# A change to a kernel

A Trainium2 kernel in raw Bass. Each change is traced through the code before it is run; then its result is given, and at the end why.

## The inputs

The reference program's inputs, by name, type and shape:

~~~text
x: float32 [3327, 512]
adj: int32 [3327, 3327]
L0_gnn_w_self: float32 [512, 512]
L0_gnn_w_neigh: float32 [512, 512]
L1_gnn_W: float32 [512, 512]
L1_gnn_a: float32 [256, 1]
L2_gnn_W_lin: float32 [512, 512]
L2_gnn_attn_w: float32 [128]
L3_gnn_W_self: float32 [512, 512]
L3_gnn_b_self: float32 [512]
L3_gnn_W_nb: float32 [512, 512]
L3_gnn_b_nb: float32 [512]
L3_gnn_W_comb: float32 [1024, 512]
L3_gnn_b_comb: float32 [512]
~~~

## The kernel

This version passes the check below. Parts that the changes do not touch are left out, as marked.

~~~python
import concourse.bass as bass
from concourse import mybir
from contextlib import ExitStack
P = 128
N, D = 3327, 512
T = (N + P - 1) // P
NP = T * P
TAIL = N - (T - 1) * P
SPLIT = 120
K = D // P
HALF = NP // 2
CT = 4
CW = CT * P
NCH = (T + CT - 1) // CT
# ... lines 15 to 24 left out
AX = mybir.AxisListType
class Chain:
    def __init__(self, eng, sem, per_step=0, step=0):
        self.eng, self.sem, self.at, self.per, self.n = eng, sem, step * per_step, per_step, 0
# ... lines 29 to 34 left out
def warm(t):
    return not isinstance(t, int) or t >= 2
def in_pairs(eng, n, body):
    body(0, 0)
    body(1, 1)
    last = n - 2 + n % 2 if n % 2 == 0 else n - 1
    with eng.Fori(2, last - 1, 2) as t:
        body(t, 0)
        body(t + 1, 1)
    for t in range(last, n):
        body(t, t % 2)
# ... lines 46 to 64 left out
def weights_block(nc, w, scr, ident, ones):
    with ExitStack() as ctx:
        def sb(name, shape, dt=F32):
            return ctx.enter_context(nc.sbuf_tensor("w_" + name, shape, dt))
        def sem(name):
            return ctx.enter_context(nc.semaphore("w_" + name))
# ... lines 71 to 90 left out
        block = ctx.enter_context(nc.Block())
# ... lines 92 to 117 left out
        def _(pool):
            pc = Chain(pool, pool_chain)
            pc(nc.gpsimd.memset(ident[:], 0.0))
            pc(nc.gpsimd.affine_select(out=ident[:], in_=ident[:], compare_op=ALU.not_equal, fill=1.0,
                                       base=0, pattern=[[-1, P]], channel_multiplier=1))
            nc.gpsimd.memset(ones[:], 1.0).then_inc(consts, 1)
# ... lines 124 to 185 left out
def layer0_block(nc, x, adj, w, scr, ident, adjT, h, scores, degree, hmean, ones):
    H, d = 4, 128
    with ExitStack() as ctx:
        def sb(name, shape, dt=F32):
            return ctx.enter_context(nc.sbuf_tensor("l0_" + name, shape, dt))
        def pb(name, shape, dt=F32):
            return ctx.enter_context(nc.psum_tensor("l0_" + name, shape, dt))
        def sem(name):
            return ctx.enter_context(nc.semaphore("l0_" + name))
# ... lines 195 to 197 left out
        avec = sb("avec", [P, 2 * d])
# ... lines 199 to 202 left out
        xin = [sb(f"xin{i}", [P, D]) for i in range(2)]
        xT = sb("xT", [P, K, P])
# ... lines 205 to 218 left out
        p_x, p_y, p_x1, p_h = pb("px", [P, D]), pb("py", [P, D]), pb("px1", [P, D]), pb("ph", [P, D])
        prod = pb("prod", [P, 2 * D])
        consts_in, x0_in, sum_done, prod_ready, score_done = (
            sem("consts_in"), sem("x0_in"), sem("sum_done"), sem("prod_ready"), sem("score_done"))
        pads_zero, last_pad = sem("pads_zero"), sem("last_pad")
        rows_in = [sem(f"rows_in{i}") for i in range(2)]
        x_in = [sem(f"x_in{i}") for i in range(2)]
        ident_ready, chain = sem("ident_ready"), sem("chain")
        conv_done, tp_done, cols_ready = sem("conv_done"), sem("tp_done"), sem("cols_ready")
        px_done, xT_ready, y_done = sem("px_done"), sem("xT_ready"), sem("y_done")
        s_ready, y_read, res_done, var_ready, std_ready, x1_ready = (
            sem("s_ready"), sem("y_read"), sem("res_done"), sem("var_ready"), sem("std_ready"), sem("x1_ready"))
        px1_done, x1T_ready, h_done, h_ready = sem("px1_done"), sem("x1T_ready"), sem("h_done"), sem("h_ready")
# ... lines 232 to 235 left out
        x_t = x[0:(T - 1) * P, :].rearrange("(t p) c -> t p c", p=P)
        x1_t = scr["x1"].rearrange("(t p) c -> t p c", p=P)
        tail = (T - 1) * P
        block = ctx.enter_context(nc.Block())
        @block.sync
        def _(sp):
# ... lines 242 to 246 left out
            def body(t, b):
                edge = isinstance(t, int) and t == T - 1
                for hf in range(2):
                    width = HALF if hf == 0 else N - HALF
                    at = slice(hf * HALF, hf * HALF + width)
                    if not (isinstance(t, int) and t == 0):
                        sp.wait_ge(rows_free[hf], 2 * t)
                    if edge:
                        sp.wait_ge(last_pad, hf + 1)
                        for lo, hi in ((0, SPLIT), (SPLIT, TAIL)):
                            sp.dma_start(rows[hf][lo:hi, 0:width],
                                         adj[tail + lo:tail + hi, at]).then_inc(rows_in[hf], 16)
                    else:
                        sp.dma_start(rows[hf][:, 0:width], adj_t[t, :, at]).then_inc(rows_in[hf], 16)
                if exists(t - 1):
                    features(t - 1, 1 - b)
            def features(t, b):
                if warm(t):
                    sp.wait_ge(res_done, t - 1)
                if isinstance(t, int) and t == T - 1:
                    sp.wait_ge(last_pad, 3)
                    for lo, hi in ((0, SPLIT), (SPLIT, TAIL)):
                        sp.dma_start(xin[b][lo:hi, :], x[tail + lo:tail + hi, :]).then_inc(x_in[b], 16)
                else:
                    sp.dma_start(xin[b][:], x_t[t]).then_inc(x_in[b], 16)
# ... lines 272 to 274 left out
        def _(pool):
# ... lines 276 to 279 left out
            def late(t, b):
                pool.wait_ge(x1_ready, t + 1)
                pool.dma_start(x1_t[t], x1[b][:]).then_inc(x1_stored[b], 16)
                pool.wait_ge(h_ready, t + 1)
# ... lines 284 to 286 left out
            def body(t, b):
                if not (isinstance(t, int) and t == 0):
                    late(t - 1, 1 - b)
# ... lines 290 to 294 left out
        def _(pe):
            pe.wait_ge(consts_in, 64)
# ... lines 297 to 307 left out
            def transpose0(t, b):
                pe.wait_ge(x_in[b], 8 * (t - b) + 16 + (16 if isinstance(t, int) and t == T - 1 else 0))
                if not (isinstance(t, int) and t == 0):
                    pe.wait_ge(xT_ready, t)
                for k in range(K):
                    last = nc.tensor.transpose(p_x[:, k * P:(k + 1) * P], xin[b][:, k * P:(k + 1) * P], ident[:])
                last.then_inc(px_done, 1)
            def project0(t):
                pe.wait_ge(xT_ready, t + 1)
# ... lines 317 to 328 left out
            def project1(t):
                pe.wait_ge(x1T_ready, t + 1)
                if not (isinstance(t, int) and t == 0):
                    pe.wait_ge(h_ready, t)
                for k in range(K):
                    last = nc.tensor.matmul(p_h[:], x1T[:, k, :], w1[:, k, :], start=(k == 0), stop=(k == K - 1))
                last.then_inc(h_done, 1)
            def body(j, b):
                if exists(j + 1):
                    columns(j + 1, 0)
                if exists(j - 1):
                    transpose1(j - 1, 1 - b)
                if exists(j):
                    project0(j)
                if exists(j + 1):
                    columns(j + 1, 1)
                    transpose0(j + 1, 1 - b)
                if exists(j - 1):
                    project1(j - 1)
# ... lines 348 to 351 left out
        def _(act):
# ... lines 353 to 372 left out
            def turned0(t):
                act.wait_ge(px_done, t + 1)
                if not (isinstance(t, int) and t == 0):
                    act.wait_ge(y_done, t)
                nc.scalar.copy(xT[:].rearrange("p k c -> p (k c)"), p_x[:]).then_inc(xT_ready, 1)
            def turned1(t):
                act.wait_ge(px1_done, t + 1)
                if not (isinstance(t, int) and t == 0):
                    act.wait_ge(h_done, t)
                nc.scalar.copy(x1T[:].rearrange("p k c -> p (k c)"), p_x1[:]).then_inc(x1T_ready, 1)
# ... lines 383 to 385 left out
            def projected(t):
                act.wait_ge(h_done, t + 1)
                nc.scalar.copy(h[:, t, :, 0:d], p_h[:].rearrange("p (h d) -> p h d", d=d)).then_inc(h_ready, 1)
            def body(j, b):
# ... lines 390 to 411 left out
        def _(dve):
            nc.vector.tensor_copy(identb[:], ident[:]).then_inc(ident_ready, 1)
            def sums(t, hf):
# ... lines 415 to 419 left out
                for k in range(2):
                    if k == 1:
                        dve.wait_ge(sum_done, 4 * t + 2 * hf + 1)
                    nc.vector.scalar_tensor_tensor(
                        out=prod[:, 0:HALF // 2], in0=rows[hf][:, k * HALF // 2:(k + 1) * HALF // 2], scalar=1.0,
                        in1=x0row[:, (2 * hf + k) * HALF // 2:(2 * hf + k + 1) * HALF // 2],
                        op0=ALU.mult, op1=ALU.mult, accum_out=s4[:, 2 * hf + k:2 * hf + k + 1]).then_inc(sum_done, 1)
# ... lines 427 to 431 left out
            def degrees(t, b):
# ... lines 433 to 437 left out
                nc.vector.scalar_tensor_tensor(out=s[b][:], in0=degree[:, bass.ds(t, 1)], scalar=1.0, in1=s1[:],
                                               op0=ALU.min, op1=ALU.mult).then_inc(s_ready, 1)
                dve.wait_ge(s_ready, 2 * t + 2)
            def head_scores(t):
                dve.wait_ge(h_ready, t + 1)
                for k in range(2):
                    nc.vector.tensor_tensor(prod[:, k * D:(k + 1) * D].rearrange("p (h d) -> p h d", d=d),
                                            h[:, t, :, 0:d],
                                            avec[:, k * d:(k + 1) * d].unsqueeze(1).to_broadcast([P, H, d]),
                                            ALU.mult).then_inc(prod_ready, 1)
                dve.wait_ge(prod_ready, 2 * t + 2)
                nc.vector.reduce_sum(scores[:, t, 0:2 * H], prod[:].rearrange("p (h d) -> p h d", d=d),
                                     AX.X).then_inc(score_done, 1)
                dve.wait_ge(score_done, t + 1)
            def norm(t, b):
# ... lines 453 to 459 left out
                if first:
                    dve.wait_ge(consts_in, 64)
                nc.vector.scalar_tensor_tensor(out=res[:], in0=nrow[:], scalar=s[b][:], in1=p_y[:],
                                               op0=ALU.mult, op1=ALU.add).then_inc(y_read, 1)
# ... lines 464 to 472 left out
            def scale(t, b):
# ... lines 474 to 477 left out
                nc.vector.tensor_scalar(x1[b][:], res[:], mv[:, 0:1], rstd[:], ALU.subtract,
                                        ALU.mult).then_inc(x1_ready, 1)
            def body(j, b):
                if exists(j + 2):
                    sums(j + 2, 0)
                if exists(j - 2):
                    head_scores(j - 2)
                if exists(j + 2):
                    sums(j + 2, 1)
                if exists(j):
                    norm(j, b)
                if exists(j + 2):
                    degrees(j + 2, b)
                if exists(j):
                    scale(j, b)
                if isinstance(j, int) and j == T - 3:
                    nc.vector.memset(xin[1][96:P, :], 0.0).then_inc(last_pad, 1)
            skewed(dve, body)
            head_scores(T - 1)
class Attention:
    def __init__(self, nc, ctx, tag, H, x_old, x_new, rho_rows, ident, h, scores, extra, mean):
        self.nc, self.ctx, self.tag, self.H, self.d = nc, ctx, tag, H, D // H
        self.ident, self.h, self.scores, self.extra, self.mean = ident, h, scores, extra, mean
        self.rho_rows = rho_rows
        self.x_in_t = x_old.rearrange("(t p) c -> t p c", p=P)
        self.x_out_t = x_new.rearrange("(t p) c -> t p c", p=P)
        self.parts = [(i, min(P, H * T - i)) for i in range(0, H * T, P)]
        sb, sem = self.sb, self.sem
# ... lines 506 to 508 left out
        self.xin = [sb(f"xin{i}", [P, D]) for i in range(2)]
# ... lines 510 to 518 left out
        self.x_in = [sem(f"x_in{i}") for i in range(2)]
        self.x_out = [sem(f"x_out{i}") for i in range(2)]
# ... lines 521 to 524 left out
    def sb(self, name, shape, dt=F32):
        return self.ctx.enter_context(self.nc.sbuf_tensor(self.tag + name, shape, dt))
    def sem(self, name):
        return self.ctx.enter_context(self.nc.semaphore(self.tag + name))
    def vector_factors(self, dve):
        nc, H, scores = self.nc, self.H, self.scores
# ... lines 531 to 535 left out
        nc.vector.reduce_max(self.smax[:], sj.rearrange("p t h -> p h t"), AX.X).then_inc(self.smax_ready, 1)
# ... lines 537 to 548 left out
    def tensor_rho(self, pe, bank):
        pe.wait_ge(self.exps_ready, 3)
        flat = self.rho[:].rearrange("p h t -> p (h t)")
        for i, (r0, n) in enumerate(self.parts):
            self.nc.tensor.transpose(bank[0:n, i * P:(i + 1) * P], flat[:, r0:r0 + n],
                                     self.ident[:]).then_inc(self.rhoT_done, 1)
# ... lines 555 to 560 left out
    def scalar_exps(self, act):
        nc, H, scores = self.nc, self.H, self.scores
        act.wait_ge(self.args_ready, 1)
        nc.scalar.activation(self.qj[:], scores[:, :, H:2 * H], ACT.Exp, scale=SLOPE - 1.0).then_inc(self.exps_ready, 1)
        nc.scalar.activation(self.rho[:].rearrange("p h t -> p t h"), scores[:, :, 0:H], ACT.Exp).then_inc(self.exps_ready, 1)
        nc.scalar.activation(self.Bj[:], scores[:, :, H:2 * H], ACT.Exp).then_inc(self.exps_ready, 1)
        act.wait_ge(self.const_ready, 1)
    def pool_scale(self, pool):
        nc, H, d, h = self.nc, self.H, self.d, self.h
# ... lines 570 to 573 left out
        def scale(t, b):
            nc.gpsimd.tensor_tensor(h[:, t, :, :], h[:, t, :, :],
                                    self.Bj[:, t, :].unsqueeze(2).to_broadcast([P, H, d + 1]),
                                    ALU.mult).then_inc(self.hB_ready, 1)
# ... lines 578 to 580 left out
        nc, H, d = self.nc, self.H, self.d
# ... lines 582 to 590 left out
    def pool_tile(self, pool, att, c, i):
        nc, H, d, z, e, rl = self.nc, self.H, self.d, self.z, self.e, self.rl
# ... lines 593 to 598 left out
        if self.mean is not None:
            nc.gpsimd.tensor_tensor(e[:], self.mean[:], self.extra[:, bass.ds(n, 1)].to_broadcast([P, D]),
                                    ALU.mult).then_inc(self.z_ready, 1)
# ... lines 602 to 604 left out
            pool.wait_ge(self.x_in[b], 8 * (n - b) + 16)
# ... lines 606 to 608 left out
        else:
            ins.then_inc(self.z_ready, 1)
            pool.wait_ge(self.z_ready, n + 1)
            pool.wait_ge(self.x_in[b], 8 * (n - b) + 16)
# ... lines 613 to 615 left out
    def scalar_tile(self, act, c, i):
        nc, z, e, rl = self.nc, self.z, self.e, self.rl
        n, b = CT * c + i, i % 2
        x = self.xin[b]
        link = Chain(act, self.act_chain, 4, n)
        if not (isinstance(n, int) and n < 2):
            act.wait_ge(self.x_out[b], 8 * (n - b))
        act.dma_start(x[:], self.x_in_t[n]).then_inc(self.x_in[b], 16)
# ... lines 624 to 634 left out
                             scale=1.0 / D).then_inc(self.var_ready, 1)
        act.wait_ge(self.rstd_ready, n + 1)
        link(nc.scalar.activation(self.shift[:], self.nm[:], ACT.Identity, scale=self.rstd[:]))
        nc.scalar.activation(x[:], x[:], ACT.Identity, bias=self.shift[:], scale=self.rstd[:]).then_inc(self.tile_done, 1)
        act.wait_ge(self.tile_done, n + 1)
        act.dma_start(self.x_out_t[n], x[:]).then_inc(self.x_out[b], 16)
        link.done()
    def stored(self, act):
        for b in range(2):
# ... lines 644 to 650 stand in the diff
    with ExitStack() as ctx:
        A = Attention(nc, ctx, "a1_", H, scr["x1"], scr["x2"], scr["rho"], ident, h, scores, empty, hmean)
        wgt = [A.sb(f"wgt{i}", [P, CW]) for i in range(W)]
        rho_b = [A.sb(f"rho_b{i}", [P, CW]) for i in range(2)]
        att = [A.sb(f"att{i}", [P, CT, H, d + 1]) for i in range(2)]
        acc = [[ctx.enter_context(nc.psum_tensor(f"a1_acc{s}_{k}", [P, D], F32)) for k in range(2)]
               for s in range(2)]
# ... lines 658 to 666 stand in the diff
                for head in range(H):
                    if not (isinstance(c, int) and c == 0 and head < 2):
                        sp.wait_ge(w_ready, T * (H * c + head - 1))
                    sp.dma_start(rho_b[head % 2][:, 0:w * P],
                                 scr["rho"][bass.ds(head * T + CT * c, w), :].rearrange("a b -> (a b)")
# ... lines 672 to 677 stand in the diff
            A.vector_factors(dve)
            A.vector_rho(dve, p_rho)
            def chunk(c, cb):
                w = chunk_tiles(c) * P
                for head in range(H):
                    dve.wait_ge(rho_in[head % 2], 32 * c + 16 * (head // 2) + 16)
                    def step(j, b):
                        b = (b + T * head) % W
                        n = T * (H * c + head) + j
                        dve.wait_ge(w_free, n + 1)
                        nc.vector.scalar_tensor_tensor(
                            out=wgt[b][:, 0:w], in0=rho_b[head % 2][:, 0:w],
                            scalar=A.qj[:, bass.ds(j, 1), head],
                            in1=adjT[:, bass.ds(j, 1), bass.ds(CW * c, w)].rearrange("p a c -> p (a c)"),
# ... lines 692 to 697 stand in the diff
            def chunk(c, cb):
                w = chunk_tiles(c)
                for head in range(H):
                    bank = acc[head % 2]
                    def step(j, b):
                        b = (b + T * head) % W
                        n = T * (H * c + head) + j
                        pe.wait_ge(w_ready, n + 1)
                        first, end = isinstance(j, int) and j == 0, isinstance(j, int) and j == T - 1
                        if isinstance(c, int) and c == 0 and head == 0:
                            pe.wait_ge(A.hB_ready, j + 1)
                        if first and not (isinstance(c, int) and c == 0 and head < 2):
                            pe.wait_ge(att_ready, H * c + head - 1)
                        for m, (i0, cnt) in enumerate(banks):
                            for i in range(i0, min(i0 + cnt, w)):
                                last = nc.tensor.matmul(
                                    bank[m][:, (i - i0) * (d + 1):(i - i0 + 1) * (d + 1)],
                                    wgt[b][:, i * P:(i + 1) * P],
                                    h[:, bass.ds(j, 1), head, :].rearrange("p a c -> p (a c)"),
                                    start=first and i == i0, stop=end, skip_group_check=True)
# ... lines 718 to 723 stand in the diff
            def chunk(c, cb):
                pool.wait_ge(att_ready, H * c + H)
                A.pool_denominators(pool, att[cb], c)
                for i in range(chunk_tiles(c)):
                    A.pool_tile(pool, att[cb], c, i)
            in_pairs(pool, NCH, chunk)
        @block.scalar
        def _(act):
            A.scalar_exps(act)
            def chunk(c, cb):
                w = chunk_tiles(c)
                for head in range(H):
                    act.wait_ge(w_free, W + T * (H * c + head + 1))
                    for m, (i0, cnt) in enumerate(banks):
                        cnt = min(i0 + cnt, w) - i0
                        if cnt > 0:
                            last = nc.scalar.copy(att[cb][:, i0:i0 + cnt, head, :],
                                                  acc[head % 2][m][:, 0:cnt * (d + 1)].rearrange("p (n c) -> p n c", c=d + 1))
                    last.then_inc(att_ready, 1)
                    if not (isinstance(c, int) and c == 0):
                        A.scalar_tile(act, c - 1, head)
# ... lines 745 to 750 stand in the diff
    Q = 4
    with ExitStack() as ctx:
        A = Attention(nc, ctx, "a2_", H, scr["x2"], scr["x3"], scr["rho"], ident, h, scores, padrow, None)
        wgt = [A.sb(f"wgt{i}", [P, Q, CW]) for i in range(2)]
        rho_b = [A.sb(f"rho_b{i}", [P, Q, CW]) for i in range(2)]
        att = A.sb("att", [P, CT, H, d + 1])
        sums = A.sb("sums", [P, 3, CW])
        acc = [[ctx.enter_context(nc.psum_tensor(f"a2_acc{s}_{k}", [P, CW], F32)) for k in range(3)]
               for s in range(2)]
        back = [ctx.enter_context(nc.psum_tensor(f"a2_back{i}", [P, CW], F32)) for i in range(2)]
        rho_in = [A.sem(f"rho_in{i}") for i in range(2)]
        w_ready, w_used, sums_ready, back_done, att_ready = (
            A.sem("w_ready"), A.sem("w_used"), A.sem("sums_ready"), A.sem("back_done"), A.sem("att_ready"))
        block = ctx.enter_context(nc.Block())
        @block.sync
        def _(sp):
            A.sync_rho(sp)
            by_head = scr["rho"].rearrange("(h t) p -> h (t p)", h=H)
            def chunk(c, cb):
                w = chunk_tiles(c) * P
                for q in range(2):
                    if not (isinstance(c, int) and c == 0):
                        sp.wait_ge(w_ready, 2 * T * (2 * c + q - 1))
                    sp.dma_start(rho_b[q][:, :, 0:w],
                                 by_head[q * Q:(q + 1) * Q, bass.ds(CW * c, w)].partition_broadcast(P)
                                 ).then_inc(rho_in[q], 16)
            for c in range(NCH):
                chunk(c, c % 2)
# ... lines 779 to 801 left out
        def _(pe):
            A.tensor_rho(pe, back[0])
            def transposes(c, q, i):
                per, at = 2 * CT * c + chunk_tiles(c) * q + i, i % 2
                if not (isinstance(per, int) and per < 2):
                    pe.wait_ge(att_ready, per - 1)
                for k in range(3):
                    last = nc.tensor.transpose(back[at][:, k * P:(k + 1) * P],
                                               sums[:, k, i * P:(i + 1) * P], ident[:])
                last.then_inc(back_done, 1)
            def unit(c, q):
                w = chunk_tiles(c) * P
                for j in range(T):
                    n = T * (2 * c + q) + j
                    pe.wait_ge(w_ready, 2 * n + 1)
                    if isinstance(c, int) and c == 0 and q == 0:
                        pe.wait_ge(A.hB_ready, j + 1)
# ... lines 819 to 851 left out
            pe.wait_ge(sums_ready, 2 * NCH)
# ... lines 853 to 855 left out
        def _(pool):
            A.pool_scale(pool)
            def chunk(c, cb):
                pool.wait_ge(att_ready, 2 * CT * c + 2 * chunk_tiles(c))
                A.pool_denominators(pool, att, c)
                for i in range(chunk_tiles(c)):
                    A.pool_tile(pool, att, c, i)
            in_pairs(pool, NCH, chunk)
        @block.scalar
        def _(act):
            A.scalar_exps(act)
            def copy_out(c, q):
                w = chunk_tiles(c)
                act.wait_ge(w_used, T * (2 * c + q + 1))
                if not (isinstance(c, int) and c == 0 and q == 0):
                    act.wait_ge(back_done, 2 * CT * c + w * q)
                for k in range(3):
                    last = nc.scalar.copy(sums[:, k, 0:w * P], acc[q][k][:, 0:w * P])
                last.then_inc(sums_ready, 1)
                if q == 0 and not (isinstance(c, int) and c == 0):
                    act.wait_ge(A.r_ready, CT * c)
                for i in range(w):
                    act.wait_ge(back_done, 2 * CT * c + w * q + i + 1)
                    nc.scalar.copy(att[:, i, q * Q:(q + 1) * Q, 0:d],
                                   back[i % 2][:, 0:2 * P].rearrange("p (h d) -> p h d", d=d))
                    nc.scalar.copy(att[:, i, q * Q:(q + 1) * Q, d],
                                   back[i % 2][:, 2 * P:3 * P].rearrange("p (h d) -> p h d", d=32)[:, :, 0]
                                   ).then_inc(att_ready, 1)
            def chunk(c, cb):
                copy_out(c, 0)
                copy_out(c, 1)
                for i in range(chunk_tiles(c)):
# ... lines 888 to 979 stand in the diff
            return ctx.enter_context(nc.semaphore("l3_" + name))
        x_t = scr["x3"].rearrange("(t p) c -> t p c", p=P)
        z_t = scr["z"].rearrange("(t p) c -> t p c", p=P)
        consts_in, w_nb_in, px_done, xT_ready, zmm_done, z_ready, ymm_done, hi_ready, lo_ready = (
            sem("consts_in"), sem("w_nb_in"), sem("px_done"), sem("xT_ready"), sem("zmm_done"),
            sem("z_ready"), sem("ymm_done"), sem("hi_ready"), sem("lo_ready"))
        x_in, z_out, xT_out, xT_in = ([sem(f"{n}{i}") for i in range(2)]
                                      for n in ("x_in", "z_out", "xT_out", "xT_in"))
        c2 = ExitStack()
        w_nb = c2.enter_context(nc.sbuf_tensor("l3_w_nb", [P, K, D], F32, side="right"))
        xT2 = [c2.enter_context(nc.sbuf_tensor(f"l3_xT2_{i}", [P, K, P], F32, side="right")) for i in range(2)]
        with ExitStack() as c1:
            def sb1(name, shape):
                return c1.enter_context(nc.sbuf_tensor("l3_" + name, shape, F32))
            def pb1(name):
                return [c1.enter_context(nc.psum_tensor(f"l3_{name}{i}", [P, D], F32)) for i in range(2)]
            xin, zt = [sb1(f"xin{i}", [P, D]) for i in range(2)], [sb1(f"zt{i}", [P, D]) for i in range(2)]
            xT = [sb1(f"xT{i}", [P, K, P]) for i in range(2)]
            bias, w_self = sb1("bias", [P, D]), sb1("w_self", [P, K, D])
            p_x, p_z = pb1("px"), pb1("pz")
            block = c1.enter_context(nc.Block())
            @block.sync
            def _(sp):
                sp.dma_start(w_self[:], scr["fold"][0]).then_inc(consts_in, 16)
                sp.dma_start(bias[:], scr["bias"]).then_inc(consts_in, 16)
                def load_x(t, b):
                    if warm(t):
                        sp.wait_ge(px_done, t - 1)
                    sp.dma_start(xin[b][:], x_t[t]).then_inc(x_in[b], 16)
                    if isinstance(t, int) and t == 1:
                        sp.dma_start(w_nb[:], scr["fold"][1]).then_inc(w_nb_in, 16)
                    if warm(t):
                        store_xT(t - 2, b)
                def store_xT(t, b):
                    sp.wait_ge(xT_ready, t + 1)
                    sp.dma_start(scr["x3T"][t], xT[b][:]).then_inc(xT_out[b], 16)
# ... lines 1016 to 1018 left out
                for t in range(2):
                    sp.wait_ge(xT_out[t], 16)
                    sp.dma_start(xT2[t][:], scr["x3T"][t]).then_inc(xT_in[t], 16)
            @block.gpsimd
            def _(pool):
                def store(t, b):
                    pool.wait_ge(z_ready, t + 1)
                    pool.dma_start(z_t[t], zt[b][:]).then_inc(z_out[b], 16)
                in_pairs(pool, T, store)
                for b in range(2):
                    pool.wait_ge(z_out[b], 16 * (T // 2))
                    pool.wait_ge(xT_out[b], 16 * (T // 2))
            @block.tensor
            def _(pe):
                pe.wait_ge(consts_in, 32)
                def transposes(t, b):
                    pe.wait_ge(x_in[b], 8 * (t - b) + 16)
                    if warm(t):
                        pe.wait_ge(xT_ready, t - 1)
                    for k in range(K):
                        last = nc.tensor.transpose(p_x[b][:, k * P:(k + 1) * P], xin[b][:, k * P:(k + 1) * P], ident[:])
                    last.then_inc(px_done, 1)
                def project_z(t, b):
                    pe.wait_ge(xT_ready, t + 1)
# ... lines 1043 to 1048 left out
                def body(t, b):
                    transposes(t, b)
                    if not (isinstance(t, int) and t == 0):
                        project_z(t - 1, 1 - b)
# ... lines 1053 to 1055 left out
            def _(act):
                def turned(t, b):
                    act.wait_ge(px_done, t + 1)
                    if warm(t):
                        act.wait_ge(zmm_done, t - 1)
                        act.wait_ge(xT_out[b], 8 * (t - b))
                    nc.scalar.copy(xT[b][:].rearrange("p k c -> p (k c)"), p_x[b][:]).then_inc(xT_ready, 1)
                in_pairs(act, T, turned)
            @block.vector
            def _(dve):
                dve.wait_ge(consts_in, 32)
                def add_bias(t, b):
                    dve.wait_ge(zmm_done, t + 1)
                    if warm(t):
                        dve.wait_ge(z_out[b], 8 * (t - b))
                    nc.vector.tensor_tensor(zt[b][:], p_z[b][:], bias[:], ALU.add).then_inc(z_ready, 1)
                in_pairs(dve, T, add_bias)
        parts = ctx.enter_context(nc.sbuf_tensor("l3_parts", [P, T, 2, D], F32R))
        with c2:
            p_y = [c2.enter_context(nc.psum_tensor(f"l3_py{i}", [P, D], F32)) for i in range(2)]
            block = c2.enter_context(nc.Block())
            @block.sync
            def _(sp):
                with sp.Fori(2, T - 1, 2) as t:
                    for b in range(2):
                        sp.wait_ge(ymm_done, t + b - 1)
                        sp.dma_start(xT2[b][:], scr["x3T"][t + b]).then_inc(xT_in[b], 16)
            @block.tensor
            def _(pe):
                def project_y(t, b):
                    if isinstance(t, int) and t == 0:
                        pe.wait_ge(w_nb_in, 16)
                    pe.wait_ge(xT_in[b], 8 * (t - b) + 16)
                    if warm(t):
                        pe.wait_ge(lo_ready, t - 1)
                    for k in range(K):
                        last = nc.tensor.matmul(p_y[b][:], xT2[b][:, k, :], w_nb[:, k, :],
                                                start=(k == 0), stop=(k == K - 1))
                    last.then_inc(ymm_done, 1)
                in_pairs(pe, T, project_y)
            @block.scalar
            def _(act):
                def high(t, b):
                    act.wait_ge(ymm_done, t + 1)
                    nc.scalar.copy(parts[:, t, 0, :], p_y[b][:]).then_inc(hi_ready, 1)
                in_pairs(act, T, high)
            @block.vector
            def _(dve):
                def low(t, b):
                    dve.wait_ge(hi_ready, t + 1)
                    nc.vector.tensor_tensor(parts[:, t, 1, :], p_y[b][:], parts[:, t, 0, :].bitcast(F32),
                                            ALU.subtract).then_inc(lo_ready, 1)
                in_pairs(dve, T, low)
        def sb(name, shape, dt=F32):
            return ctx.enter_context(nc.sbuf_tensor("l3_" + name, shape, dt))
        C = 4
        cols = [sb(f"cols{i}", [P, CW], F32R) for i in range(C)]
        xin = [sb(f"xres{i}", [P, D]) for i in range(2)]
# ... lines 1114 to 1128 left out
        block = ctx.enter_context(nc.Block())
        @block.sync
        def _(sp):
            def load(t, b):
                if warm(t):
                    sp.wait_ge(o_out[b], 8 * (t - b))
                sp.dma_start(xin[b][:], x_t[t]).then_inc(in_[b], 16)
                sp.dma_start(zin[b][:], z_t[t]).then_inc(in_[b], 16)
            def store(t, b):
                sp.wait_ge(o_ready, t + 1)
                if isinstance(t, int) and t == T - 1:
                    for lo, hi in ((0, SPLIT), (SPLIT, TAIL)):
                        sp.dma_start(out[tail + lo:tail + hi, :], zin[b][lo:hi, :]).then_inc(o_out[b], 16)
                else:
                    sp.dma_start(out_t[t], zin[b][:]).then_inc(o_out[b], 16)
            def body(t, b):
                if warm(t):
                    store(t - 2, b)
                load(t, b)
# ... lines 1148 to 1153 left out
        def _(act):
            act.sem_inc(cols_free, C)
            def group(g, gb):
                w = chunk_tiles(g) * P
                def convert(j, b):
                    b = (b + T * gb) % C
                    act.wait_ge(cols_free, T * g + j + 1)
                    nc.scalar.copy(cols[b][:, 0:w],
                                   adjT[:, bass.ds(j, 1), bass.ds(CW * g, w)].rearrange("p a c -> p (a c)")
                                   ).then_inc(cols_ready, 1)
                in_fours(act, T, convert)
            in_pairs(act, NCH, group)
        @block.tensor
        def _(pe):
            def group(g, gb):
                def step(j, b):
                    b = (b + T * gb) % C
                    first, end = isinstance(j, int) and j == 0, isinstance(j, int) and j == T - 1
                    if first and warm(g):
                        pe.wait_ge(acc_read, CT * (g - 1))
# ... lines 1174 to 1185 left out
        def _(pool):
            nc.gpsimd.memset(mhalf[:], -0.5).then_inc(const_ready, 1)
            pool.wait_ge(const_ready, 1)
            def root(t, b):
                pool.wait_ge(var_ready, t + 1)
                nc.gpsimd.tensor_tensor(rstd[:], ve[:], mhalf[:], ALU.pow).then_inc(rstd_ready, 1)
            in_pairs(pool, T, root)
        @block.vector
        def _(dve):
# ... lines 1195 to 1201 left out
            def tile(t, b, sums):
                link = Chain(dve, chain, 2, t)
                dve.wait_ge(in_[b], 16 * (t - b) + 32)
                nc.vector.scalar_tensor_tensor(out=zin[b][:], in0=sums[:], scalar=rdeg[:, bass.ds(t, 1)], in1=zin[b][:],
                                               op0=ALU.mult, op1=ALU.add).then_inc(acc_read, 1)
# ... lines 1207 to 1215 left out
                nc.vector.tensor_scalar(zin[b][:], xin[b][:], mv[:, 0:1], rstd[:], ALU.subtract,
                                        ALU.mult).then_inc(o_ready, 1)
# ... lines 1218 to 1220 left out
def build(nc, w, out):
    x, adj = w["x"], w["adj"]
    def dram(name, shape):
        return nc.dram_tensor(name, shape, F32, kind="Internal").ap()
    scr = {"w0t": dram("w0t", [P, K, D]), "w2t": dram("w2t", [P, K, D]), "fold": dram("fold", [2, P, K, D]),
           "x0": dram("x0_row", [NP]), "bias": dram("bias_all", [P, D]),
           "nrow": dram("nrow", [P, D]), "x1": dram("x1", [NP, D]), "x2": dram("x2", [NP, D]),
           "x3": dram("x3", [NP, D]), "z": dram("z", [NP, D]), "x3T": dram("x3T", [T, P, K, P]),
           "rho": dram("rho", [8 * T, P])}
    with ExitStack() as ctx:
        def sb(name, shape, dt=F32):
            return ctx.enter_context(nc.sbuf_tensor(name, shape, dt))
        ident = sb("ident", [P, P])
        ones = sb("ones", [P, P])
        weights_block(nc, w, scr, ident, ones)
        degree = sb("degree", [P, T])
        padrow = sb("padrow", [P, T])
        empty = sb("empty", [P, T])
        adjT = sb("adjT", [P, T, NP], U8)
        with ExitStack() as c2:
            hbuf = c2.enter_context(nc.sbuf_tensor("hbuf", [P, T * (D + 8)], F32))
            scores = c2.enter_context(nc.sbuf_tensor("scores", [P, T, 16], F32))
            h1 = hbuf[:, 0:T * (D + 4)].rearrange("p (t h d) -> p t h d", t=T, h=4)
            h2 = hbuf[:].rearrange("p (t h d) -> p t h d", t=T, h=8)
# ... lines 1245 to 1252 stand in the diff
    with ExitStack() as ctx:
        zeroed = ctx.enter_context(nc.semaphore("pad_zeroed"))
        block = ctx.enter_context(nc.Block())
        @block.vector
        def _(dve):
            nc.vector.tensor_scalar(empty[:], degree[:], 0.0, None, ALU.is_equal)
            nc.vector.memset(padrow[:], 0.0).then_inc(zeroed, 1)
            dve.wait_ge(zeroed, 1)
            nc.vector.tensor_copy(padrow[:, T - 1:T], ident[:, P - 1:P])
_INS = ['x', 'adj', 'L0_gnn_w_self', 'L0_gnn_w_neigh', 'L1_gnn_W', 'L1_gnn_a', 'L2_gnn_W_lin', 'L2_gnn_attn_w',
        'L3_gnn_W_self', 'L3_gnn_b_self', 'L3_gnn_W_nb', 'L3_gnn_b_nb', 'L3_gnn_W_comb', 'L3_gnn_b_comb']
def kernel(**inputs):
# ... lines 1265 to 1270 left out
    for name in _INS:
        a = _np.ascontiguousarray(inputs[name])
        arrays[f"in_{name}_dram"] = a
        aps[name] = nc.dram_tensor(f"in_{name}_dram", a.shape, _mybir.dt.from_np(a.dtype), kind="ExternalInput").ap()
# ... lines 1275 to 1278 left out
~~~

## The check

Each version is built for the chip and then run in the instruction-level simulator with its race detector on. The run must end, and the outputs must be finite and agree with the reference within bounds. A version can fail by a data race, a semaphore race, a deadlock, NaN or inf, wrong values, a read of memory that it has not written, or a refusal by the build. The simulator fills memory that was never written with NaN and refuses most reads of bytes that still belong to an earlier tile.

## Change 1, to the kernel above

~~~diff
--- before.py
+++ after.py
@@ -644,7 +644,106 @@
             act.wait_ge(self.x_out[b], 16 * (T // 2))
 def chunk_tiles(c):
     return T - CT * (NCH - 1) if isinstance(c, int) and c == NCH - 1 else CT
-def attention1_block(nc, scr, ident, adjT, h, scores, empty, hmean):
+class Projection2:
+    SCALAR = 9
+    STORED = CT * (NCH - 2)
+    def __init__(self, nc, ctx, layer1, free_bank, attn_w, w2t, ident, h, scores):
+        self.nc, self.layer1, self.ident, self.h, self.scores = nc, layer1, ident, h, scores
+        self.H, self.d, self.attn_w, self.w2t, self.x_t = 8, 64, attn_w, w2t, layer1.x_out_t
+        def sb(name, shape):
+            return ctx.enter_context(nc.sbuf_tensor("p2_" + name, shape, F32))
+        def pb(name):
+            return ctx.enter_context(nc.psum_tensor("p2_" + name, [P, D], F32))
+        def sem(name):
+            return ctx.enter_context(nc.semaphore("p2_" + name))
+        self.w2, self.avec, self.prod = sb("w2", [P, K, D]), sb("avec", [P, 2 * self.d]), sb("prod", [P, 2 * D])
+        self.xin = [sb(f"xin{i}", [P, D]) for i in range(2)]
+        self.xT = [sb(f"xT{i}", [P, K, P]) for i in range(2)]
+        self.p_x, self.p_h = [free_bank, pb("px1")], [pb("ph0"), pb("ph1")]
+        self.consts_in, self.px_done, self.xT_ready, self.h_done, self.h_ready, self.prod_ready, self.score_done = (
+            sem(n) for n in ("consts_in", "px_done", "xT_ready", "h_done", "h_ready", "prod_ready", "score_done"))
+        self.x_in = [sem(f"x_in{i}") for i in range(2)]
+    def sync_consts(self, sp):
+        sp.dma_start(self.w2[:], self.w2t).then_inc(self.consts_in, 16)
+        sp.dma_start(self.avec[:], self.attn_w.partition_broadcast(P)).then_inc(self.consts_in, 16)
+    def sync(self, sp):
+        def load(t, b):
+            if warm(t):
+                sp.wait_ge(self.px_done, t - 1)
+            sp.dma_start(self.xin[b][:], self.x_t[t]).then_inc(self.x_in[b], 16)
+        for b in range(2):
+            sp.wait_ge(self.layer1.x_out[b], 8 * self.STORED)
+        load(0, 0)
+        load(1, 1)
+        with sp.Fori(2, self.STORED - 1, 2) as t:
+            load(t, 0)
+            load(t + 1, 1)
+        for t in range(self.STORED, T):
+            sp.wait_ge(self.layer1.x_out[t % 2], 8 * (t - t % 2) + 16)
+            load(t, t % 2)
+    def tensor(self, pe):
+        nc, p_x, p_h, xin, xT = self.nc, self.p_x, self.p_h, self.xin, self.xT
+        pe.wait_ge(self.consts_in, 32)
+        def transposes(t, b):
+            pe.wait_ge(self.x_in[b], 8 * (t - b) + 16)
+            if warm(t):
+                pe.wait_ge(self.xT_ready, t - 1)
+            for k in range(K):
+                last = nc.tensor.transpose(p_x[b][:, k * P:(k + 1) * P], xin[b][:, k * P:(k + 1) * P], self.ident[:])
+            last.then_inc(self.px_done, 1)
+        def project(t, b):
+            pe.wait_ge(self.xT_ready, t + 1)
+            if not (isinstance(t, int) and t < 2):
+                pe.wait_ge(self.h_ready, t - 1)
+            for k in range(K):
+                last = nc.tensor.matmul(p_h[b][:], xT[b][:, k, :], self.w2[:, k, :], start=(k == 0), stop=(k == K - 1))
+            last.then_inc(self.h_done, 1)
+        def body(t, b):
+            transposes(t, b)
+            if not (isinstance(t, int) and t == 0):
+                project(t - 1, 1 - b)
+        in_pairs(pe, T, body)
+        project(T - 1, 1)
+    def copy_h(self, eng, copy, t, b):
+        eng.wait_ge(self.h_done, t + 1)
+        copy(self.h[:, t, :, 0:self.d], self.p_h[b][:].rearrange("p (h d) -> p h d", d=self.d)).then_inc(self.h_ready, 1)
+    def vector(self, dve):
+        nc, H, d, h, prod = self.nc, self.H, self.d, self.h, self.prod
+        nc.vector.memset(h[:, :, :, d:d + 1], 1.0)
+        def head_scores(t):
+            dve.wait_ge(self.h_ready, t + 1)
+            for k in range(2):
+                nc.vector.tensor_tensor(prod[:, k * D:(k + 1) * D].rearrange("p (h d) -> p h d", d=d), h[:, t, :, 0:d],
+                                        self.avec[:, k * d:(k + 1) * d].unsqueeze(1).to_broadcast([P, H, d]),
+                                        ALU.mult).then_inc(self.prod_ready, 1)
+            dve.wait_ge(self.prod_ready, 2 * t + 2)
+            nc.vector.reduce_sum(self.scores[:, t, 0:2 * H], prod[:].rearrange("p (h d) -> p h d", d=d),
+                                 AX.X).then_inc(self.score_done, 1)
+            dve.wait_ge(self.score_done, t + 1)
+        def body(t, b, copies):
+            dve.wait_ge(self.px_done, t + 1)
+            if warm(t):
+                dve.wait_ge(self.h_done, t - 1)
+            nc.vector.tensor_copy(self.xT[b][:].rearrange("p k c -> p (k c)"), self.p_x[b][:]).then_inc(self.xT_ready, 1)
+            if warm(t):
+                head_scores(t - 2)
+            if copies and not (isinstance(t, int) and t == 0):
+                self.copy_h(dve, nc.vector.tensor_copy, t - 1, 1 - b)
+        dve.wait_ge(self.consts_in, 32)
+        body(0, 0, True)
+        body(1, 1, True)
+        for lo, hi, copies in ((2, self.SCALAR + 1, True), (self.SCALAR + 1, T, False)):
+            with dve.Fori(lo, hi - 1, 2) as t:
+                body(t, 0, copies)
+                body(t + 1, 1, copies)
+        head_scores(T - 2)
+        head_scores(T - 1)
+    def scalar(self, act):
+        self.copy_h(act, self.nc.scalar.copy, self.SCALAR, 1)
+        with act.Fori(self.SCALAR + 1, T - 1, 2) as t:
+            self.copy_h(act, self.nc.scalar.copy, t, 0)
+            self.copy_h(act, self.nc.scalar.copy, t + 1, 1)
+def attention1_block(nc, scr, ident, adjT, h, h_next, scores, empty, hmean, attn_w):
     H, d = 4, 128
     W = 4
     banks = [(0, 3), (3, 1)]
@@ -658,9 +757,11 @@
         p_rho = ctx.enter_context(nc.psum_tensor("a1_p_rho", [P, D], F32))
         rho_in = [A.sem(f"rho_in{i}") for i in range(2)]
         w_ready, w_free, att_ready = A.sem("w_ready"), A.sem("w_free"), A.sem("att_ready")
+        P2 = Projection2(nc, ctx, A, p_rho, attn_w, scr["w2t"], ident, h_next, scores)
         block = ctx.enter_context(nc.Block())
         @block.sync
         def _(sp):
+            P2.sync_consts(sp)
             A.sync_rho(sp)
             def chunk(c, cb):
                 w = chunk_tiles(c)
@@ -672,6 +773,7 @@
                                  .partition_broadcast(P)).then_inc(rho_in[head % 2], 16)
             for c in range(NCH):
                 chunk(c, c % 2)
+            P2.sync(sp)
         @block.vector
         def _(dve):
             dve.sem_inc(w_free, W)
@@ -692,6 +794,8 @@
                             op0=ALU.max, op1=ALU.mult).then_inc(w_ready, 1)
                     in_fours(dve, T, step)
             in_pairs(dve, NCH, chunk)
+            dve.wait_ge(w_free, W + T * H * NCH)
+            P2.vector(dve)
         @block.tensor
         def _(pe):
             A.tensor_rho(pe, p_rho)
@@ -718,6 +822,7 @@
                         last.then_inc(w_free, 1)
                     in_fours(pe, T, step)
             in_pairs(pe, NCH, chunk)
+            P2.tensor(pe)
         @block.gpsimd
         def _(pool):
             A.pool_scale(pool)
@@ -745,6 +850,7 @@
             in_pairs(act, NCH, chunk)
             for i in range(chunk_tiles(NCH - 1)):
                 A.scalar_tile(act, NCH - 1, i)
+            P2.scalar(act)
             A.stored(act)
 def attention2_block(nc, scr, ident, adjT, h, scores, padrow):
     H, d = 8, 64
@@ -888,92 +994,6 @@
                     A.scalar_tile(act, c, i)
             in_pairs(act, NCH, chunk)
             A.stored(act)
-def project2_block(nc, scr, attn_w, ident, h, scores):
-    H, d = 8, 64
-    with ExitStack() as ctx:
-        def sb(name, shape, dt=F32):
-            return ctx.enter_context(nc.sbuf_tensor("p2_" + name, shape, dt))
-        def pb(name):
-            return ctx.enter_context(nc.psum_tensor("p2_" + name, [P, D], F32))
-        def sem(name):
-            return ctx.enter_context(nc.semaphore("p2_" + name))
-        w2 = sb("w2", [P, K, D])
-        avec = sb("avec", [P, 2 * d])
-        prod = sb("prod", [P, 2 * D])
-        xin = [sb(f"xin{i}", [P, D]) for i in range(2)]
-        xT = [sb(f"xT{i}", [P, K, P]) for i in range(2)]
-        p_x, p_h = ([pb(f"{n}{i}") for i in range(2)] for n in ("px", "ph"))
-        consts_in, px_done, xT_ready, h_done, h_ready, prod_ready, score_done = (
-            sem("consts_in"), sem("px_done"), sem("xT_ready"), sem("h_done"), sem("h_ready"),
-            sem("prod_ready"), sem("score_done"))
-        x_in = [sem(f"x_in{i}") for i in range(2)]
-        x_t = scr["x2"].rearrange("(t p) c -> t p c", p=P)
-        block = ctx.enter_context(nc.Block())
-        @block.sync
-        def _(sp):
-            sp.dma_start(w2[:], scr["w2t"]).then_inc(consts_in, 16)
-            sp.dma_start(avec[:], attn_w.partition_broadcast(P)).then_inc(consts_in, 16)
-            def body(t, b):
-                if warm(t):
-                    sp.wait_ge(px_done, t - 1)
-                sp.dma_start(xin[b][:], x_t[t]).then_inc(x_in[b], 16)
-            in_pairs(sp, T, body)
-        @block.gpsimd
-        def _(pool):
-            nc.gpsimd.memset(h[:, :, :, d:d + 1], 1.0)
-        @block.tensor
-        def _(pe):
-            pe.wait_ge(consts_in, 32)
-            def transposes(t, b):
-                pe.wait_ge(x_in[b], 8 * (t - b) + 16)
-                if warm(t):
-                    pe.wait_ge(xT_ready, t - 1)
-                for k in range(K):
-                    last = nc.tensor.transpose(p_x[b][:, k * P:(k + 1) * P], xin[b][:, k * P:(k + 1) * P], ident[:])
-                last.then_inc(px_done, 1)
-            def project(t, b):
-                pe.wait_ge(xT_ready, t + 1)
-                if not (isinstance(t, int) and t < 2):
-                    pe.wait_ge(h_ready, t - 1)
-                for k in range(K):
-                    last = nc.tensor.matmul(p_h[b][:], xT[b][:, k, :], w2[:, k, :], start=(k == 0), stop=(k == K - 1))
-                last.then_inc(h_done, 1)
-            def body(t, b):
-                transposes(t, b)
-                if not (isinstance(t, int) and t == 0):
-                    project(t - 1, 1 - b)
-            in_pairs(pe, T, body)
-            project(T - 1, 1)
-        @block.vector
-        def _(dve):
-            def body(t, b):
-                dve.wait_ge(px_done, t + 1)
-                if warm(t):
-                    dve.wait_ge(h_done, t - 1)
-                nc.vector.tensor_copy(xT[b][:].rearrange("p k c -> p (k c)"), p_x[b][:]).then_inc(xT_ready, 1)
-                if warm(t):
-                    head_scores(t - 2)
-            def head_scores(t):
-                dve.wait_ge(h_ready, t + 1)
-                for k in range(2):
-                    nc.vector.tensor_tensor(prod[:, k * D:(k + 1) * D].rearrange("p (h d) -> p h d", d=d),
-                                            h[:, t, :, 0:d],
-                                            avec[:, k * d:(k + 1) * d].unsqueeze(1).to_broadcast([P, H, d]),
-                                            ALU.mult).then_inc(prod_ready, 1)
-                dve.wait_ge(prod_ready, 2 * t + 2)
-                nc.vector.reduce_sum(scores[:, t, 0:2 * H], prod[:].rearrange("p (h d) -> p h d", d=d),
-                                     AX.X).then_inc(score_done, 1)
-                dve.wait_ge(score_done, t + 1)
-            dve.wait_ge(consts_in, 32)
-            in_pairs(dve, T, body)
-            head_scores(T - 2)
-            head_scores(T - 1)
-        @block.scalar
-        def _(act):
-            def body(t, b):
-                act.wait_ge(h_done, t + 1)
-                nc.scalar.copy(h[:, t, :, 0:d], p_h[b][:].rearrange("p (h d) -> p h d", d=d)).then_inc(h_ready, 1)
-            in_pairs(act, T, body)
 def layer3_block(nc, out, scr, ident, adjT, degree):
     with ExitStack() as ctx:
         def sem(name):
@@ -1245,8 +1265,7 @@
             hmean = c2.enter_context(nc.sbuf_tensor("hmean", [P, D], F32))
             layer0_block(nc, x, adj, w, scr, ident, adjT, h1, scores, degree, hmean, ones)
             pad_block(nc, padrow, empty, degree, ident)
-            attention1_block(nc, scr, ident, adjT, h1, scores, empty, hmean)
-            project2_block(nc, scr, w["L2_gnn_attn_w"], ident, h2, scores)
+            attention1_block(nc, scr, ident, adjT, h1, h2, scores, empty, hmean, w["L2_gnn_attn_w"])
             attention2_block(nc, scr, ident, adjT, h2, scores, padrow)
         layer3_block(nc, out, scr, ident, adjT, degree)
 def pad_block(nc, padrow, empty, degree, ident):
~~~

### Trace

1. The diff, in order.
 - `project2_block` becomes class `Projection2`: SBUF `w2`, `avec`, `prod`, `xin`, `xT`; PSUM `p_x = [free_bank, px1]`, `p_h`; own semaphores.
 - `sync` gates loads of x2 on `layer1.x_out`; `vector` moves the ones memset to the Vector queue and does some `h` copies; `scalar` does the rest.
 - `attention1_block` builds P2 with `p_rho`, and appends its parts to the sync, vector, tensor and scalar queues.
 - `project2_block` and its call go; `h2` and `attn_w` are passed in.

2. Constants: T = 26, NCH = 7, last chunk 2 tiles, STORED = 20, SCALAR = 9.

3. PSUM: `acc` holds 4 banks, `p_rho` 1, `px1`, `ph0`, `ph1` 3. That is 8 banks of 2 KiB, the exact capacity.

4. SBUF: P2 adds 8192 + 512 + 4096 + 4096 + 4096 = 20992 bytes. Attention 1's printed buffers are 8192 + 4096 + 16512 = 28800, giving 49792. Attention 2, which already fits with the same `hbuf`, `scores` and `adjT`, prints 16384 + 16384 + 8320 + 6144 = 47232, and its H-sized Attention tensors are larger. The excess of the printed buffers is 2560 bytes. Persistent printed tensors come to about 145.7 KB, so the printed sum is about 195.4 KB against about 213 KB usable, before the Attention object. The two xin take 4096, z and e likely as much; the remaining tensors are left out. Nothing printed overflows.

5. Does x2 get read before it is stored? `act.dma_start(self.x_out_t[n], x[:]).then_inc(self.x_out[b], 16)` gives 16 per store per slot. The first gate is 8 × 20 = 160, ten stores: tiles 0 to 19. The loop `Fori(2, 19, 2)` covers 2 to 19. Then tile 20 needs 8·20 + 16 = 176, tile 25 needs 8·24 + 16 = 208 on slot 1, all 13 stores. The scalar queue waits `x_out[b]` at 8·(n − b) before reusing the slot, so two stores never share a count in flight. Closed.

6. Does `h2` overwrite live `h1` data in `hbuf`? The vector queue waits `w_free >= W + T * H * NCH`, 4 + 728 = 732, every matmul's increment. Those matmuls waited `hB_ready`, so the pool's scaling is finished too. The scalar queue waited for the same total before its last bank copy. `scores` was read by the exps, which tensor waited for through `exps_ready`. Live data is safe.

7. Does `p_rho` get overwritten early? Its reader is in `vector_rho`, whose output feeds the rho store, then `rho_in`, then `w_ready`, which tensor waits for before P2. That chain orders the reuse. The ones memset touches column 64 only, apart from columns 0:64, and its reader is in the next block. Fp32 copies from PSUM by Vector and Scalar are legal.

8. Loop coverage in `vector`: bodies 0 and 1, then `Fori(2, 9, 2)` gives 2 to 9 with copies, then `Fori(10, 25, 2)` gives 10 to 25 without. Body t copies t − 1, so Vector copies tiles 0 to 8. Scalar copies 9, then 10 to 25. Each tile is copied once, and parities match: 9 uses slot 1.

9. Deadlock? `project(t)` waits `h_ready >= t - 1`. Scalar reaches its P2 part after its stores; after its last bank copy it needs only pool and its own work. Tensor at project(11) may wait for Scalar's copy 9, which needs `h_done >= 10`, already given by project(9). No cycle appears.

10. `h_ready` now has two incrementing engines. Is Scalar's copy 9 ordered after Vector's copy 8? Scalar waits only `h_done >= 10`, from project(9). project(9) waits `xT_ready >= 10` and `h_ready >= 8`. Vector body(9) runs: the xT copy, giving `xT_ready` 10; then `head_scores(7)`; then `copy_h` of tile 8, whose increment is meant to be number 9.

11. So after `xT_ready` is 10, tensor may finish project(9) and reach `h_done` 10 while Vector is still in `head_scores(7)`. The transposes(10) before project(9) wait `x_in` and `xT_ready >= 9`, and load 10 waits `px_done >= 9`; none contains copy 8. With `h_ready` at 8, Scalar's copy 9 can raise it to 9 first.

12. Who waits for 9? `head_scores(8)` in body(10) waits `h_ready >= 9` and reads `h[:, 8]`; project(10) waits `h_ready >= 9` and overwrites `p_h[0]`, which copy 8 reads. The first can be met by the wrong increment; project(10) first needs `xT_ready` 11, issued after copy 8 on Vector, which covers copy 8 there. For `head_scores(8)`, the Trainium skill says a same-engine read after write on Vector needs a semaphore, and this wait can no longer prove it.

13. Does timing save it? Scalar must first finish its final tiles, so it usually arrives late and increment 9 usually comes from Vector. That is a duration, not an ordering: no wait on Scalar's queue before copy 9 includes copy 8. Later handoffs are Scalar-only. Earlier ones are Vector-only. The fault sits at this one boundary.

14. Weighing: storage, stores, aliasing and loop ranges hold. The remaining defect is two unordered increments on `h_ready` around values 9 and 10, with a wait at 9 that either can satisfy. A race detector should report the semaphore before any data consequence; values would probably come out right by timing.

Verdict before the run: it fails with a semaphore race (chance of passing: 17 in 100).

### Result

The version failed with a semaphore race.

~~~text
SemaphoreRace: Activation (I-7447) increments semaphore 182:p2_h_ready from 9 to 10 and is not ordered after DVE (I-14075)'s wait for it >= 9, which can be met by DVE (I-4009) (incremented it to 9) and also by this update: on hardware the wait may pass after either.
~~~

## Trying a fix

Steps 10 to 12 found it: DVE (I-4009), raising `h_ready` to 9, is `copy_h` of tile 8; Activation (I-7447), 9 to 10, is the copy of tile 9; DVE (I-14075) is likely in `head_scores(8)`. A wait on Scalar for `SCALAR` supplies the missing order.

~~~diff
--- before.py
+++ after.py
@@ -740,4 +740,5 @@
         head_scores(T - 1)
     def scalar(self, act):
+        act.wait_ge(self.h_ready, self.SCALAR)
         self.copy_h(act, self.nc.scalar.copy, self.SCALAR, 1)
         with act.Fori(self.SCALAR + 1, T - 1, 2) as t:
~~~

Scalar's increment to 10 then follows all nine Vector increments, so waits for 9 on the Vector and Tensor queues can be met only by copy 8. Copy 8 needs `project(8)`, which needs Vector copies only up to tile 6; every store precedes the new wait, so no cycle forms. No storage or count changes. The remaining risk is a fault elsewhere that the first one hid, such as a reuse resting on left-out lines. Chance of passing: 88 in 100.

The patched version passed the check.

The run confirms that the added wait puts Scalar's first increment behind Vector's ninth, and shows no second fault; the patched version was not run on a chip. It cures the fault and keeps the split of copies. It gives up the overlap of copy 8 with copy 9, which use different `p_h` banks. No other handoff on `h_ready` needs such a wait: it changes engine only there.

## Why change 1 failed

The deciding rule is that of a wait for at least a count: an increment it did not count, and by which it can also be met, must be ordered after the wait or after the increments it counted. The message supplies the first half; the pass bears out the second. Before the change every copy ran on Scalar. On a chip the harm is not shown: in the Trainium skill's VectorE measurements one intervening Vector op removes the stale read, and body(10)'s xT copy is one.

The trace in hindsight. The verdict was right, by the right cause. Steps 10 to 12 decided it, and they hold for `head_scores(8)`. Step 12 leaves out that body(10)'s xT copy also stands before `head_scores(8)`, which bears on the chip. Step 13's expectation that Vector makes 9 first is confirmed by the message for this run. The patched version's pass settles that step 4's unclosed space sum fits; step 4 guessed at the Attention object's tensors, and step 7 rested on left-out lines of `vector_rho`, where the pass shows no fault.

To carry over. When work that increments one counting semaphore is split between two engines, take each wait that counts only the first engine's increments, and check that the second engine's first increment is ordered after that wait or after the increments that it counts.
